# Reordering of the two layernorm variance chains across PSUM banks, engines and the per-period schedule

A Trainium2 kernel in raw Bass, reviewed for correctness before it was run.

## The reference

~~~python
import numpy as np
import jax
import jax.numpy as jnp
def _softmax(x, axis=-1):
    return jax.nn.softmax(x, axis=axis)
def _gelu(x):
    return jax.nn.gelu(x, approximate=True)
def _silu(x):
    return jax.nn.silu(x)
def _sigmoid(x):
    return jax.nn.sigmoid(x)
def _layernorm(x, axis=-1, eps=1e-05):
    m = jnp.mean(x, axis=axis, keepdims=True)
    v = jnp.var(x, axis=axis, keepdims=True)
    return (x - m) / jnp.sqrt(v + eps)
def _scatter_add(tgt, idx, src, axis=0):
    return tgt.at[idx].add(src)
def _segment_sum(src, seg, n):
    return jax.ops.segment_sum(src, seg, n)
kernel_name = 'mk_recurrent_d1_jaxref_r8_6560c7'
def setup_inputs(seed: int=0):
    np.random.seed(seed)
    _w = jnp.asarray
    def _L0_attn_setup():
        import jax, jax.numpy as jnp
        import numpy as np
        B, S, D, H, L, F = (4, 256, 128, 16, 8, 512)
        DH = D // H
        def _ln(x, g, b):
            m = jnp.mean(x, axis=-1, keepdims=True)
            v = jnp.mean((x - m) ** 2, axis=-1, keepdims=True)
            return (x - m) * jax.lax.rsqrt(v + 1e-05) * g + b
        def _phi(t):
            return jax.nn.elu(t) + 1.0
        key = jax.random.key(seed)
        ks = jax.random.split(key, 12)
        s = 0.02
        n = jax.random.normal
        return {'x': n(ks[0], (B, S, D), jnp.float32), 'Wq': n(ks[1], (L, D, D), jnp.float32) * s, 'bq': jnp.zeros((L, D), jnp.float32), 'Wk': n(ks[2], (L, D, D), jnp.float32) * s, 'bk': jnp.zeros((L, D), jnp.float32), 'Wv': n(ks[3], (L, D, D), jnp.float32) * s, 'bv': jnp.zeros((L, D), jnp.float32), 'Wo': n(ks[4], (L, D, D), jnp.float32) * s, 'bo': jnp.zeros((L, D), jnp.float32), 'g1': jnp.ones((L, D), jnp.float32), 'be1': jnp.zeros((L, D), jnp.float32), 'g2': jnp.ones((L, D), jnp.float32), 'be2': jnp.zeros((L, D), jnp.float32), 'W1': n(ks[5], (L, D, F), jnp.float32) * s, 'c1': jnp.zeros((L, F), jnp.float32), 'W2': n(ks[6], (L, F, D), jnp.float32) * s, 'c2': jnp.zeros((L, D), jnp.float32), 'gf': jnp.ones((D,), jnp.float32), 'bef': jnp.zeros((D,), jnp.float32)}
    _L0_attn_in = _L0_attn_setup()
    def _L0_ffn_setup():
        import jax, jax.numpy as jnp
        import numpy as np
        B, S, D, H, E = (64, 128, 128, 64, 8)
        EPS = 1e-05
        key = jax.random.key(seed)
        ks = jax.random.split(key, 8)
        x = jax.random.normal(ks[0], (B, S, D), jnp.float32)
        return {'x': x, 'ln_g': jnp.ones((D,), jnp.float32), 'ln_b': jnp.zeros((D,), jnp.float32), 'bn_g': jnp.ones((D,), jnp.float32), 'bn_b': jnp.zeros((D,), jnp.float32), 'bn_mean': jax.random.normal(ks[1], (D,), jnp.float32) * 0.01, 'bn_var': jnp.ones((D,), jnp.float32), 'Wr': jax.random.normal(ks[2], (D, E), jnp.float32) * 0.02, 'br': jnp.zeros((E,), jnp.float32), 'W_down': jax.random.normal(ks[3], (E, D, H), jnp.float32) * 0.02, 'b_down': jnp.zeros((E, H), jnp.float32), 'W_up': jax.random.normal(ks[4], (E, H, D), jnp.float32) * 0.02, 'b_up': jnp.zeros((E, D), jnp.float32)}
    _L0_ffn_in = _L0_ffn_setup()
    _d = {'L0_attn_x': _L0_attn_in['x'], 'L0_attn_Wq': _L0_attn_in['Wq'], 'L0_attn_bq': _L0_attn_in['bq'], 'L0_attn_Wk': _L0_attn_in['Wk'], 'L0_attn_bk': _L0_attn_in['bk'], 'L0_attn_Wv': _L0_attn_in['Wv'], 'L0_attn_bv': _L0_attn_in['bv'], 'L0_attn_Wo': _L0_attn_in['Wo'], 'L0_attn_bo': _L0_attn_in['bo'], 'L0_attn_g1': _L0_attn_in['g1'], 'L0_attn_be1': _L0_attn_in['be1'], 'L0_attn_g2': _L0_attn_in['g2'], 'L0_attn_be2': _L0_attn_in['be2'], 'L0_attn_W1': _L0_attn_in['W1'], 'L0_attn_c1': _L0_attn_in['c1'], 'L0_attn_W2': _L0_attn_in['W2'], 'L0_attn_c2': _L0_attn_in['c2'], 'L0_attn_gf': _L0_attn_in['gf'], 'L0_attn_bef': _L0_attn_in['bef'], 'L0_ffn_ln_g': _L0_ffn_in['ln_g'], 'L0_ffn_ln_b': _L0_ffn_in['ln_b'], 'L0_ffn_bn_g': _L0_ffn_in['bn_g'], 'L0_ffn_bn_b': _L0_ffn_in['bn_b'], 'L0_ffn_bn_mean': _L0_ffn_in['bn_mean'], 'L0_ffn_bn_var': _L0_ffn_in['bn_var'], 'L0_ffn_Wr': _L0_ffn_in['Wr'], 'L0_ffn_br': _L0_ffn_in['br'], 'L0_ffn_W_down': _L0_ffn_in['W_down'], 'L0_ffn_b_down': _L0_ffn_in['b_down'], 'L0_ffn_W_up': _L0_ffn_in['W_up'], 'L0_ffn_b_up': _L0_ffn_in['b_up']}
    _x0 = _d['L0_attn_x']
    _d['L0_attn_x'] = jax.random.normal(jax.random.fold_in(jax.random.key(seed), 1), (8, 512, 128), dtype=_x0.dtype)
    del _x0
    return _d
def reference(L0_attn_x, L0_attn_Wq, L0_attn_bq, L0_attn_Wk, L0_attn_bk, L0_attn_Wv, L0_attn_bv, L0_attn_Wo, L0_attn_bo, L0_attn_g1, L0_attn_be1, L0_attn_g2, L0_attn_be2, L0_attn_W1, L0_attn_c1, L0_attn_W2, L0_attn_c2, L0_attn_gf, L0_attn_bef, L0_ffn_ln_g, L0_ffn_ln_b, L0_ffn_bn_g, L0_ffn_bn_b, L0_ffn_bn_mean, L0_ffn_bn_var, L0_ffn_Wr, L0_ffn_br, L0_ffn_W_down, L0_ffn_b_down, L0_ffn_W_up, L0_ffn_b_up):
    def _L0_attn_ref(x, Wq, bq, Wk, bk, Wv, bv, Wo, bo, g1, be1, g2, be2, W1, c1, W2, c2, gf, bef):
        import jax, jax.numpy as jnp
        import numpy as np
        B, S, D, H, L, F = (4, 256, 128, 16, 8, 512)
        DH = D // H
        def _ln(x, g, b):
            m = jnp.mean(x, axis=-1, keepdims=True)
            v = jnp.mean((x - m) ** 2, axis=-1, keepdims=True)
            return (x - m) * jax.lax.rsqrt(v + 1e-05) * g + b
        def _phi(t):
            return jax.nn.elu(t) + 1.0
        b, s, d = x.shape
        def layer(h, p):
            wq, bq_, wk, bk_, wv, bv_, wo, bo_, g1_, be1_, g2_, be2_, w1, c1_, w2, c2_ = p
            q = _phi((h @ wq + bq_).reshape(b, s, H, DH))
            k = _phi((h @ wk + bk_).reshape(b, s, H, DH))
            v = (h @ wv + bv_).reshape(b, s, H, DH)
            kv = jnp.einsum('bshd,bshm->bhdm', k, v)
            z = 1.0 / (jnp.einsum('bshd,bhd->bsh', q, k.sum(axis=1)) + 1e-06)
            att = jnp.einsum('bshd,bhdm,bsh->bshm', q, kv, z).reshape(b, s, d)
            h = h + att @ wo + bo_
            h = _ln(h, g1_, be1_)
            y = jax.nn.gelu(h @ w1 + c1_, approximate=False) @ w2 + c2_
            return (_ln(h + y, g2_, be2_), None)
        params = (Wq, bq, Wk, bk, Wv, bv, Wo, bo, g1, be1, g2, be2, W1, c1, W2, c2)
        h, _ = jax.lax.scan(layer, x, params)
        return _ln(h, gf, bef)
    def _L0_ffn_ref(x, ln_g, ln_b, bn_g, bn_b, bn_mean, bn_var, Wr, br, W_down, b_down, W_up, b_up):
        import jax, jax.numpy as jnp
        import numpy as np
        B, S, D, H, E = (64, 128, 128, 64, 8)
        EPS = 1e-05
        mu = jnp.mean(x, axis=-1, keepdims=True)
        var = jnp.var(x, axis=-1, keepdims=True)
        z = (x - mu) * jax.lax.rsqrt(var + EPS) * ln_g + ln_b
        z_sent = jnp.mean(z, axis=1)
        z_bn = (z_sent - bn_mean) * jax.lax.rsqrt(bn_var + EPS) * bn_g + bn_b
        probs = jax.nn.softmax(z_bn @ Wr + br, axis=-1)
        idx = jnp.argmax(probs, axis=-1)
        gate = jnp.take_along_axis(probs, idx[:, None], axis=1)[:, 0]
        h = jax.nn.relu(jnp.einsum('bsd,bdh->bsh', z, W_down[idx]) + b_down[idx][:, None, :])
        y = jnp.einsum('bsh,bhd->bsd', h, W_up[idx]) + b_up[idx][:, None, :]
        return y * gate[:, None, None]
    x = L0_attn_x
    xn = _layernorm(x, axis=-1)
    s = _L0_attn_ref(xn, L0_attn_Wq, L0_attn_bq, L0_attn_Wk, L0_attn_bk, L0_attn_Wv, L0_attn_bv, L0_attn_Wo, L0_attn_bo, L0_attn_g1, L0_attn_be1, L0_attn_g2, L0_attn_be2, L0_attn_W1, L0_attn_c1, L0_attn_W2, L0_attn_c2, L0_attn_gf, L0_attn_bef)
    g = _silu(_L0_ffn_ref(xn, L0_ffn_ln_g, L0_ffn_ln_b, L0_ffn_bn_g, L0_ffn_bn_b, L0_ffn_bn_mean, L0_ffn_bn_var, L0_ffn_Wr, L0_ffn_br, L0_ffn_W_down, L0_ffn_b_down, L0_ffn_W_up, L0_ffn_b_up))
    x = x + s * g
    return x
_drawn_inputs = setup_inputs
def setup_inputs(seed=0):
    import zlib
    import numpy as np
    out = dict(_drawn_inputs(seed))
    spreads = {'L0_attn_bq': (0.0, 2.0),
     'L0_attn_bk': (0.0, 2.0),
     'L0_attn_bv': (0.0, 0.8),
     'L0_attn_bo': (0.0, 0.8),
     'L0_attn_g1': (1.0, 0.6),
     'L0_attn_be1': (0.0, 0.8),
     'L0_attn_g2': (1.0, 0.6),
     'L0_attn_be2': (0.0, 0.8),
     'L0_attn_c1': (0.0, 0.8),
     'L0_attn_c2': (0.0, 0.8),
     'L0_attn_gf': (1.0, 0.6),
     'L0_attn_bef': (0.0, 0.8),
     'L0_ffn_ln_g': (1.0, 0.6),
     'L0_ffn_ln_b': (0.0, 0.8),
     'L0_ffn_bn_g': (1.0, 0.6),
     'L0_ffn_bn_b': (0.0, 0.649),
     'L0_ffn_bn_var': (1.0, 0.6),
     'L0_ffn_br': (0.0, 0.8),
     'L0_ffn_b_down': (0.0, 0.8),
     'L0_ffn_b_up': (0.0, 0.8)}
    factors = {'L0_attn_Wq': 200.0,
     'L0_attn_Wk': 200.0,
     'L0_attn_Wv': 8.0,
     'L0_attn_Wo': 8.0,
     'L0_attn_W1': 8.0,
     'L0_attn_W2': 8.0,
     'L0_ffn_bn_mean': 8.0,
     'L0_ffn_Wr': 5.837,
     'L0_ffn_W_down': 8.0,
     'L0_ffn_W_up': 8.0}
    for name, (base, spread) in spreads.items():
        noise = np.random.default_rng([zlib.crc32(name.encode()), seed]).standard_normal(out[name].shape)
        drawn = base * np.exp(spread * noise) if base else spread * noise
        out[name] = jnp.asarray(drawn.astype(out[name].dtype))
    for name, factor in factors.items():
        out[name] = (out[name] * factor).astype(out[name].dtype)
    return out
~~~

## The kernel before

This version passed the check below.

Parts that the change does not touch are left out, as marked.

~~~python
import concourse.bass as bass
from concourse import mybir
from contextlib import ExitStack
P = 128
EPS = 1e-5
DEN_EPS = 1e-6
def build(nc, x, Wq, bq, Wk, bk, Wv, bv, Wo, bo, g1, be1, g2, be2, W1, c1, W2, c2, gf, bef,
          ln_g, ln_b, bn_g, bn_b, bn_mean, bn_var, Wr, br, W_down, b_down, W_up, b_up, out):
    F32 = mybir.dt.float32
    F32R = mybir.dt.float32r
    I32 = mybir.dt.int32
    ALU = mybir.AluOpType
    ACT = mybir.ActivationFunctionType
    AX = mybir.AxisListType
    SEQS, S, D = x.shape
    L = Wq.shape[0]
    F = W1.shape[2]
    FC = F // P
    DH = D // 16
    UNITS = L * SEQS
    TT = S // P
    E, _, HID = W_down.shape
# ... lines 23 to 25 left out
    with ExitStack() as ctx:
        def sb(name, shape, dt=F32):
            return ctx.enter_context(nc.sbuf_tensor(name, shape, dt))
        def ps(name, shape):
            return ctx.enter_context(nc.psum_tensor(name, shape, F32))
        def sem(name):
            return ctx.enter_context(nc.semaphore(name))
# ... lines 33 to 45 left out
        NVEC = 7 * L + FC * L + 6
        R_C1 = 7 * L
        R_FFN = R_C1 + FC * L
        cols = sb("cols", [P, NVEC])
        NLV = 7 + FC
# ... lines 51 to 123 left out
        KV_KSUM, KVT, KVO = small_ps[:, 0:P + 1], small_ps[:, 2 * P:3 * P], small_ps[:, 3 * P:4 * P]
        BIAS, COLB = small_ps[:, 0:2 * P], small_ps[:, 2 * P:2 * P + 8]
# ... lines 126 to 150 left out
        LOADS = 8 * 16
        ATT_STEPS, FFN_STEPS = 7, 7
# ... lines 153 to 256 left out
        def dve_fold_c1(dve, l, wait_free):
# ... lines 258 to 260 left out
            nc.vector.tensor_tensor(c1_f[:, :], colb[:, 1:1 + FC], lv_f[:, V_C1:V_C1 + FC],
                                    ALU.add).then_inc(s["c1_ready"], 1)
        def dve_fold_cb2(dve, l, wait_free):
            if wait_free:
                dve.wait_ge(s["sq2_s"], l * SEQS)
                dve.wait_ge(s["z2_s"], l * SEQS)
            nc.vector.tensor_copy(cb2[:, :], colb[:, 1 + FC:2 + FC]).then_inc(s["cb2_ready"], 1)
        def pe_fold_biases(pe, l, wait_free):
            pe.wait_ge(s["raw_loaded"], l * LOADS + LOADS)
# ... lines 270 to 309 left out
        with nc.Block() as block:
# ... lines 311 to 335 left out
            @block.gpsimd
            def _(pool):
                c = s["const_ready"]
                nc.gpsimd.memset(ident[:, :], 0.0).then_inc(c, 1)
                nc.gpsimd.memset(ones[:, :], 1.0).then_inc(c, 1)
                nc.gpsimd.memset(mean_f32[:, :], 1.0 / D).then_inc(c, 1)
                nc.gpsimd.memset(eps_col[:, :], EPS).then_inc(c, 1)
                nc.gpsimd.memset(neg1_col[:, :], -1.0).then_inc(c, 1)
                nc.gpsimd.memset(den_eps_col[:, :], DEN_EPS).then_inc(c, 1)
                nc.gpsimd.iota(expert_m8[:, :], pattern=[[1, E]], base=-E, channel_multiplier=0,
                               allow_small_or_imprecise_dtypes=True).then_inc(c, 1)
                pool.wait_ge(c, 7)
                nc.gpsimd.affine_select(out=ident[:, :], in_=ident[:, :], pattern=[[-1, P]], compare_op=ALU.not_equal,
                                        fill=1.0, base=0, channel_multiplier=1).then_inc(c, 1)
                nc.gpsimd.affine_select(out=head_mask[:, :], in_=ones[:, :], pattern=[[-DH, D // DH], [0, DH]],
                                        compare_op=ALU.is_ge, fill=0.0, base=0, channel_multiplier=1).then_inc(c, 1)
                pool.wait_ge(c, 9)
                nc.gpsimd.affine_select(out=head_mask[:, :], in_=head_mask[:, :], pattern=[[DH, D // DH], [0, DH]],
                                        compare_op=ALU.is_ge, fill=0.0, base=DH - 1, channel_multiplier=-1).then_inc(c, 1)
                nc.gpsimd.tensor_tensor(centre[:, :], ident[:, :], mean_f32[:, :], ALU.subtract).then_inc(c, 1)
                nc.gpsimd.memset(kv1[:, :, 2 * D:2 * D + 1], 1.0).then_inc(c, 1)
                nc.gpsimd.tensor_copy(mean_mat[:, :], mean_f32[:, :]).then_inc(c, 1)
            @block.scalar
            def _(act):
                act.wait_ge(s["const_ready"], 13)
                act.wait_ge(s["stats"], SEQS * TT)
                nc.scalar.activation(std_x[:, :], mv[:, :, 1], ACT.Sqrt, bias=eps_col[:, :]).then_inc(s["rstd_x"], 1)
                act.wait_ge(s["stats"], SEQS * TT + 2)
                nc.scalar.activation(t_x[:, :], t_x[:, :], ACT.Sqrt, bias=eps_col[:, :]).then_inc(s["rstd_x"], 1)
                act.wait_ge(s["cols_ready"], 1)
                nc.scalar.activation(bn_v[:, 0:1], cols[:, R_FFN + 5:R_FFN + 6], ACT.Sqrt, bias=eps_col[:, :]).then_inc(s["rstd_x"], 1)
                for b in range(SEQS):
                    act.wait_ge(s["zin_ps"], b + 1)
                    nc.scalar.activation(z_hi[:, b, :], kv_ps[b % 2][:, :, :], ACT.Identity).then_inc(s["zin_hi"], 1)
                    act.wait_ge(s["zff_ps"], b + 1)
                    nc.scalar.activation(zf_fm[:, b, :], up_ps[b % 2][:, :], ACT.Identity,
# ... lines 372 to 377 left out
                for b in range(SEQS):
                    act.wait_ge(s["eh_ps"], b + 1)
                    act.wait_ge(e_in[b % 2], 64 * (b // 2 + 1))
                    nc.scalar.activation(e_hid[:, b % 2, :], q_ps[0:HID, :] if b % 2 else att_ps[0:HID, :], ACT.Relu,
                                         bias=eb_down[:, b % 2:b % 2 + 1]).then_inc(s["eh"], 1)
                    act.wait_ge(s["ey"], b + 1)
                    nc.scalar.activation(gate_tm[:, b, :, :], e_y[:, b % 2, :], ACT.Silu,
                                         scale=gate_bc[:, b:b + 1]).then_inc(s["gated"], 1)
            @block.tensor
            def _(pe):
# ... lines 388 to 390 left out
                for b in range(SEQS):
                    pe.wait_ge(s["xn"], 8 * b + 8)
                    if b >= 2:
                        pe.wait_ge(s["state"], b - 1)
                    for t in range(TT):
                        last = nc.tensor.transpose(kv_ps[b % 2][:, t // 2, (t % 2) * P:(t % 2 + 1) * P],
# ... lines 397 to 405 left out
                pe.wait_ge(s["row_in"], 64)
                nc.tensor.matmul(down_ps[0:SEQS, 0:E], z_bn[:, :], wr_sb[:, :], start=True, stop=True).then_inc(s["logit_ps"], 1)
                pe.wait_ge(s["cols_ready"], 1)
                pe_fold_biases(pe, 0, False)
                pe.wait_ge(s["pmax_r"], 3)
                nc.tensor.matmul(down_ps[:, 0:SEQS], ones[0:SEQS, :], gate_d[:, :], start=True, stop=True).then_inc(s["gate_ps"], 1)
                pe.wait_ge(s["gate_bc_r"], 1)
                for b in range(SEQS):
# ... lines 414 to 424 left out
            def _(dve):
# ... lines 426 to 465 left out
                for b in range(SEQS):
                    if b >= 2:
                        dve.wait_ge(s["zff_ps"], b - 1)
                    for t in range(TT):
                        i = b * TT + t
                        nc.vector.tensor_scalar(xn_tm[:, b % 2, t * D:(t + 1) * D], x_tm[:, b, t, :], mv[:, i, 0:1],
                                                r_x[:, i:i + 1], ALU.subtract, ALU.mult).then_inc(s["xn"], 1)
                        nc.vector.tensor_scalar(zf_tm[:, b % 2, t * D:(t + 1) * D], x_tm[:, b, t, :], mv[:, i, 0:1],
                                                r_f[:, i:i + 1], ALU.subtract, ALU.mult).then_inc(s["xn"], 1)
                    if b >= 1:
                        c = b - 1
                        dve.wait_ge(s["zin_hi"], c + 1)
                        nc.vector.tensor_tensor(z_lo[:, c, :], kv_ps[c % 2][:, :, :], z_hi[:, c, :].bitcast(F32),
                                                ALU.subtract).then_inc(s["state"], 1)
                c = SEQS - 1
                dve.wait_ge(s["zin_hi"], c + 1)
                nc.vector.tensor_tensor(z_lo[:, c, :], kv_ps[c % 2][:, :, :], z_hi[:, c, :].bitcast(F32),
                                        ALU.subtract).then_inc(s["state"], 1)
                ch = s["bn_chain"]
                dve.wait_ge(s["rstd_x"], 3)
                nc.vector.reciprocal(bn_v[:, 1:2], bn_v[:, 0:1]).then_inc(ch, 1)
                dve.wait_ge(ch, 1)
                dve.wait_ge(s["zff"], SEQS)
                nc.vector.tensor_scalar(z_bn[:, :], zf_sum[:, :], 1.0 / S, None, ALU.mult).then_inc(ch, 1)
                dve.wait_ge(ch, 2)
                nc.vector.tensor_scalar(z_bn[:, :], z_bn[:, :], cols[:, R_FFN + 4:R_FFN + 5], bn_v[:, 1:2],
                                        ALU.subtract, ALU.mult).then_inc(ch, 1)
                dve.wait_ge(ch, 3)
                nc.vector.tensor_scalar(z_bn[:, :], z_bn[:, :], cols[:, R_FFN + 2:R_FFN + 3],
                                        cols[:, R_FFN + 3:R_FFN + 4], ALU.mult, ALU.add).then_inc(ch, 1)
                lgs = s["logit"]
                dve.wait_ge(s["logit_ps"], 1)
                nc.vector.tensor_tensor(lg[:, :], down_ps[0:SEQS, 0:E], br_bc[:, :], ALU.add).then_inc(lgs, 1)
                dve.wait_ge(lgs, 1)
                nc.vector.reduce_max(r_cols[:, 2:3], lg[:, :], AX.X).then_inc(lgs, 1)
                dve.wait_ge(lgs, 2)
                nc.vector.tensor_scalar(r_cols[:, 0:1], r_cols[:, 2:3], -1.0, None, ALU.mult).then_inc(lgs, 1)
                dve.wait_ge(s["softmax_e"], 1)
                nc.vector.reciprocal(r_cols[:, 3:4], r_cols[:, 1:2]).then_inc(lgs, 1)
                dve.wait_ge(lgs, 4)
                nc.vector.tensor_scalar(lg_e[:, :], lg_e[:, :], r_cols[:, 3:4], None, ALU.mult).then_inc(lgs, 1)
                dve.wait_ge(lgs, 5)
                pm = s["pmax_r"]
                nc.vector.reduce_max(r_cols[:, 4:5], lg_e[:, :], AX.X).then_inc(pm, 1)
                dve.wait_ge(pm, 1)
                nc.vector.tensor_scalar(gate_d[:, :], ident[0:SEQS, 0:SEQS], r_cols[:, 4:5], None, ALU.mult).then_inc(pm, 2)
                nc.vector.tensor_scalar(lg[:, :], lg_e[:, :], r_cols[:, 4:5], None, ALU.is_equal).then_inc(lgs, 1)
                dve.wait_ge(lgs, 6)
                nc.vector.tensor_tensor(lg[:, :], lg[:, :], expert_m8[:, :], ALU.mult).then_inc(lgs, 1)
                dve.wait_ge(lgs, 7)
                nc.vector.tensor_reduce(r_cols[:, 5:6], lg[:, :], AX.X, ALU.min).then_inc(lgs, 1)
                dve.wait_ge(lgs, 8)
                nc.vector.tensor_scalar(expert_i[:, :], r_cols[:, 5:6], float(E), None, ALU.add).then_inc(s["routed"], 1)
                dve_fold_att_biases(dve, 0, False)
                dve.wait_ge(s["attb_ready"], 5)
# ... lines 521 to 523 left out
                dve.wait_ge(s["gate_ps"], 1)
                nc.vector.tensor_copy(gate_bc[:, :], down_ps[:, 0:SEQS]).then_inc(s["gate_bc_r"], 1)
                for b in range(SEQS):
                    dve.wait_ge(s["ey_ps"], b + 1)
# ... lines 528 to 530 left out
                    nc.vector.tensor_tensor(e_y[:, b % 2, :].rearrange("p (t d) -> p t d", d=D),
                                            up_ps[b % 2][:, :].rearrange("p (t d) -> p t d", d=D),
                                            eb_up[:, b % 2, :].unsqueeze(1).to_broadcast([P, TT, D]),
                                            ALU.add).then_inc(s["ey"], 1)
        def three_pass(dst, w_hi, w_lo, a_hi, a_lo, start, stop):
            nc.tensor.matmul(dst, w_hi, a_hi, start=start, stop=False)
            nc.tensor.matmul(dst, w_lo, a_hi, start=False, stop=False)
            return nc.tensor.matmul(dst, w_hi, a_lo, start=False, stop=stop)
        def is_unit(u):
            return not isinstance(u, int) or 0 <= u < UNITS
        def after_first(u):
            return not isinstance(u, int) or u > 0
        def is_layer(l):
            return not isinstance(l, int) or l < L
        def pe_kv(pe, u, b):
            pe.wait_ge(s["state"], u + 1)
            if after_first(u):
                pe.wait_ge(s["kv_biased"], u * 2)
# ... lines 549 to 560 left out
                       True, True).then_inc(s["qproj"], 1)
        def pe_kv_ksum(pe, u):
            pe.wait_ge(s["kphi"], u + 1)
            if after_first(u):
                pe.wait_ge(s["kvo_sb"], u)
            for t in range(TT):
                last = nc.tensor.matmul(KV_KSUM, k_phi[:, t, :], kv1[:, t, D:2 * D + 1], start=(t == 0), stop=(t == TT - 1))
            last.then_inc(s["kv_ps"], 1)
        def pe_kv_transpose(pe, u):
            pe.wait_ge(s["kvblk"], u + 1)
            nc.tensor.transpose(KVT, kv_blk[:, :], ident[:, :]).then_inc(s["kvt_ps"], 1)
        def pe_kvo_den(pe, u):
            pe.wait_ge(s["kvt_sb"], u + 1)
            nc.tensor.matmul(KVO, kvT_blk[:, :], wo_c[:, :], start=True, stop=True).then_inc(s["kvo_ps"], 1)
            pe.wait_ge(s["qphi"], u + 1)
            if is_unit(u - 3):
                pe.wait_ge(s["lnv2_s"], u - 2)
            nc.tensor.matmul(up_ps[1][:, :], ksum_blk[:, :], q_phi[:, :], start=True, stop=True).then_inc(s["den_ps"], 1)
        def pe_att(pe, u, b):
            if after_first(u):
                pe.wait_ge(s["z1_s"], u)
            three_pass(att_ps[:, :], cg2_hi[:, :], cg2_lo[:, :], z_hi[:, b, :], z_lo[:, b, :], True, False)
            pe.wait_ge(s["kvo_sb"], u + 1)
            pe.wait_ge(s["qn"], u + 1)
            nc.tensor.matmul(att_ps[:, :], kvo[:, :], q_n[:, :], start=False, stop=True).then_inc(s["att_done"], 1)
        def pe_var1(pe, u):
            if is_unit(u - 1):
                pe.wait_ge(s["gelu"], u * FC - 1)
            pe.wait_ge(s["sq1hi_s"], u + 1)
            nc.tensor.matmul(up_ps[0][:, :], mean_mat[:, :], sq1_hi[:, :], start=True, stop=False)
            pe.wait_ge(s["sq1lo_s"], u + 1)
            nc.tensor.matmul(up_ps[0][:, :], mean_mat[:, :], sq1_lo[:, :], start=False, stop=True).then_inc(s["var1"], 1)
        def pe_var2(pe, u):
            if is_unit(u + 1):
                pe.wait_ge(s["gelu"], (u + 2) * FC)
            pe.wait_ge(s["sq2hi_s"], u + 1)
            nc.tensor.matmul(up_ps[1][:, :], mean_mat[:, :], sq2_hi[:, :], start=True, stop=False)
            pe.wait_ge(s["sq2lo_s"], u + 1)
            nc.tensor.matmul(up_ps[1][:, :], mean_mat[:, :], sq2_lo[:, :], start=False, stop=True).then_inc(s["var2"], 1)
        def pe_up(pe, u, b):
            pe.wait_ge(s["z1lo_s"], u + 1)
            if is_unit(u + 1):
                pe.wait_ge(s["den_sb"], u + 2)
            pe.wait_ge(s["lnv1_s"], u + 1)
            for j in range(FC):
                if j >= 2:
                    pe.wait_ge(s["gelu"], u * FC + j - 1)
                three_pass(up_ps[j % 2][:, :], w1_hi[:, j * P:(j + 1) * P], w1_lo[:, j * P:(j + 1) * P],
                           z1_hi[:, b % 2, :], z1_lo[:, b % 2, :], True, True).then_inc(s["up"], 1)
        def pe_down(pe, u, b):
            if after_first(u):
                pe.wait_ge(s["z2_s"], u)
            three_pass(down_ps[:, :], cg1_hi[:, :], cg1_lo[:, :], z1_hi[:, b % 2, :], z1_lo[:, b % 2, :], True, False)
            for j in range(FC):
                pe.wait_ge(s["hid_lo_s"], u * FC + j + 1)
                last = three_pass(down_ps[:, :], w2_hi[:, j, :], w2_lo[:, j, :], hid_hi[:, j, :], hid_lo[:, j, :],
                                  False, j == FC - 1)
            last.then_inc(s["down"], 1)
        def pe_period(pe, l, b):
            p = l * SEQS + b
            att, ffn, ln1, ln2, proj = is_unit(p), is_unit(p - 2), is_unit(p - 1), is_unit(p - 3), is_unit(p + 1)
            if ffn:
                if b == 2:
                    pe.wait_ge(s["w1_split"], l * 2 + 2)
                pe_up(pe, p - 2, b)
            if att:
                if b == SEQS - 1:
                    if is_layer(l + 1):
                        pe.wait_ge(s["attb_ready"], l * 5 + 10)
                pe_kv_ksum(pe, p)
            if ln1:
                pe_var1(pe, p - 1)
            if att:
                pe_kv_transpose(pe, p)
            if ln2:
                pe_var2(pe, p - 3)
            if proj:
                if b == SEQS - 1:
                    pe.wait_ge(s["wqkv_split"], l * 2 + 4)
                pe_kv(pe, p + 1, (b + 1) % SEQS)
            if att:
                if b == 0:
                    pe.wait_ge(s["wo_ready"], l + 1)
                pe_kvo_den(pe, p)
            if proj:
                pe_q(pe, p + 1, (b + 1) % SEQS)
            if ffn:
                if b == 2:
                    pe.wait_ge(s["ffnw_split"], l * 4 + 4)
                pe_down(pe, p - 2, b)
            if att:
# ... lines 652 to 655 left out
                pe_fold_biases(pe, l + 1, True)
        def act_period(act, l, b):
            p = l * SEQS + b
            att, ffn, ln1, ln2, proj = is_unit(p), is_unit(p - 2), is_unit(p - 1), is_unit(p - 3), is_unit(p + 1)
            u, v = p - 2, p - 3
            if ffn:
                if b == 2:
                    act.wait_ge(s["c1_ready"], l + 1)
                for j in range(FC):
                    act.wait_ge(s["up"], u * FC + j + 1)
                    if after_first(u):
                        act.wait_ge(s["hid_lo_s"], (u - 1) * FC + j + 1)
                    nc.scalar.activation(hid[:, j, :], up_ps[j % 2][:, :], ACT.Gelu,
                                         bias=c1_f[:, j:j + 1]).then_inc(s["gelu"], 1)
            nc.scalar.preload_act_table_set("natural_log_exp_and_others")
            if ln1:
                act.wait_ge(s["var1"], p)
                nc.scalar.activation(lnv1[:, :], up_ps[0][:, :], ACT.Ln, bias=eps_col[:, :]).then_inc(s["lnv1_s"], 1)
            if ln2:
                act.wait_ge(s["var2"], v + 1)
                nc.scalar.activation(lnv2[:, :], up_ps[1][:, :], ACT.Ln, bias=eps_col[:, :]).then_inc(s["lnv2_s"], 1)
            if ln1:
                act.wait_ge(s["lnv1_s"], p)
                if after_first(p - 1):
                    act.wait_ge(s["z1_s"], p - 1)
                nc.scalar.activation(rstd1[:, :], lnv1[:, :], ACT.Exp, scale=-0.5).then_inc(s["rstd1_s"], 1)
            if ln2:
                act.wait_ge(s["lnv2_s"], v + 1)
                if after_first(v):
                    act.wait_ge(s["z2_s"], v)
                nc.scalar.activation(rstd2[:, :], lnv2[:, :], ACT.Exp, scale=-0.5).then_inc(s["rstd2_s"], 1)
            if att:
                act.wait_ge(s["den_ps"], p + 1)
                nc.scalar.activation(den[:, :], up_ps[1][:, :], ACT.Ln, bias=den_eps_col[:, :]).then_inc(s["den_sb"], 1)
                act.wait_ge(s["den_sb"], p + 1)
                if after_first(p):
                    act.wait_ge(s["qn"], p)
                nc.scalar.activation(rden[:, :], den[:, :], ACT.Exp, scale=-1.0).then_inc(s["rden_s"], 1)
            if proj:
                act.wait_ge(s["kmin"], p + 2)
                if after_first(p + 1):
                    act.wait_ge(s["kphi"], p + 1)
                nc.scalar.activation(k_exp[:, :, :], k_min[:, :, :], ACT.Exp, bias=neg1_col[:, :]).then_inc(s["kexp"], 1)
                act.wait_ge(s["qmin"], p + 2)
                if after_first(p + 1):
                    act.wait_ge(s["qphi"], p + 1)
                nc.scalar.activation(q_exp[:, :], q_min[:, :], ACT.Exp).then_inc(s["qexp"], 1)
            nc.scalar.preload_act_table_set("gelu_and_others")
            if ffn:
# ... lines 705 to 707 left out
                if after_first(u):
                    act.wait_ge(s["sq2lo_s"], u)
                nc.scalar.activation(sq2[:, :], down_ps[:, :], ACT.Square, bias=cb2[:, :]).then_inc(s["sq2_s"], 1)
            if att:
                act.wait_ge(s["att_done"], p + 1)
                if b == 0:
                    act.wait_ge(s["cb1_ready"], l + 1)
                if after_first(p):
                    act.wait_ge(s["sq1lo_s"], p)
                nc.scalar.activation(sq1[:, :], att_ps[:, :], ACT.Square, bias=cb1[:, :]).then_inc(s["sq1_s"], 1)
        def dve_kv_bias(dve, u):
            if after_first(u):
                dve.wait_ge(s["kv_ps"], u)
            for i in range(2):
                dve.wait_ge(s["kvproj"], u * 2 + i + 1)
                nc.vector.tensor_tensor(kv1[:, 2 * i:2 * i + 2, 0:2 * D], kv_ps[i][:, :, :],
                                        bkv1_bc[:, :].unsqueeze(1).to_broadcast([P, 2, 2 * D]),
                                        ALU.add).then_inc(s["kv_biased"], 1)
            if after_first(u):
                dve.wait_ge(s["kexp"], u)
            dve.wait_ge(s["kv_biased"], u * 2 + 2)
            nc.vector.tensor_scalar(k_min[:, :, :], kv1[:, :, 0:D], 1.0, None, ALU.min).then_inc(s["kmin"], 1)
        def dve_q_min(dve, u):
            dve.wait_ge(s["qproj"], u + 1)
            if after_first(u):
                dve.wait_ge(s["qexp"], u)
            nc.vector.tensor_scalar(q_min[:, :], q_ps[:, :], bq_f[:, 0:1], 0.0, ALU.add, ALU.min).then_inc(s["qmin"], 1)
        def dve_phi(dve, u):
            dve.wait_ge(s["kexp"], u + 1)
            nc.vector.tensor_scalar(k_exp[:, :, :], k_exp[:, :, :], -1.0, 1.0, ALU.add, ALU.add).then_inc(s["kexpm1"], 1)
            dve.wait_ge(s["kexpm1"], u + 1)
            nc.vector.tensor_tensor(k_phi[:, :, :], k_exp[:, :, :], kv1[:, :, 0:D], ALU.max).then_inc(s["kphi"], 1)
            dve.wait_ge(s["qexp"], u + 1)
            nc.vector.tensor_scalar(q_exp[:, :], q_exp[:, :], -1.0, 1.0, ALU.add, ALU.add).then_inc(s["qexpm1"], 1)
            dve.wait_ge(s["qexpm1"], u + 1)
            if after_first(u):
                dve.wait_ge(s["qn"], u)
            nc.vector.scalar_tensor_tensor(q_phi[:, :], q_ps[:, :], bq_f[:, 1:2], q_exp[:, :],
                                           ALU.add, ALU.max).then_inc(s["qphi"], 1)
        def dve_blocks(dve, u):
            dve.wait_ge(s["kv_ps"], u + 1)
            if after_first(u):
                dve.wait_ge(s["den_ps"], u)
            nc.vector.tensor_scalar(ksum_blk[:, :], head_mask[:, :], KV_KSUM[:, D:D + 1], None, ALU.mult).then_inc(s["ksumblk"], 1)
            nc.vector.tensor_tensor(kv_blk[:, :], KV_KSUM[:, 0:D], head_mask[:, :], ALU.mult).then_inc(s["kvblk"], 1)
        def dve_kvt(dve, u):
            dve.wait_ge(s["kvt_ps"], u + 1)
            if after_first(u):
                dve.wait_ge(s["kvo_ps"], u)
            nc.vector.tensor_copy(kvT_blk[:, :], KVT).then_inc(s["kvt_sb"], 1)
        def dve_kvo(dve, u):
            dve.wait_ge(s["kvo_ps"], u + 1)
            if after_first(u):
                dve.wait_ge(s["att_done"], u)
            nc.vector.tensor_copy(kvo[:, :], KVO).then_inc(s["kvo_sb"], 1)
        def dve_period(dve, l, b):
            p = l * SEQS + b
            att, ffn, ln1, ln2, proj = is_unit(p), is_unit(p - 2), is_unit(p - 1), is_unit(p - 3), is_unit(p + 1)
            u, v = p - 2, p - 3
            fold = is_layer(l + 1)
            folded = not isinstance(l, int) or 0 < l < L
            if ln1:
                dve.wait_ge(s["sq1_s"], p)
                if after_first(p - 1):
                    dve.wait_ge(s["var1"], p - 1)
                nc.vector.tensor_copy(sq1_hi[:, :], sq1[:, :]).then_inc(s["sq1hi_s"], 1)
            if b == 0 and folded:
                dve_split_cg2(dve, l, True)
            if b == 2 and folded:
                dve_split_ffn(dve, l, True)
            if ffn:
                if after_first(u):
                    dve.wait_ge(s["down"], u)
                for j in range(FC):
                    dve.wait_ge(s["gelu"], u * FC + j + 1)
                    nc.vector.tensor_copy(hid_hi[:, j, :], hid[:, j, :]).then_inc(s["hid_hi_s"], 1)
            if att:
                dve_blocks(dve, p)
                dve_kvt(dve, p)
            if proj:
                dve_kv_bias(dve, p + 1)
            if ln1:
                dve.wait_ge(s["rstd1_s"], p)
                if after_first(p - 1):
                    dve.wait_ge(s["z1lo_s"], p - 1)
                nc.vector.scalar_tensor_tensor(z1[:, :], att_ps[:, :], cb1[:, :], rstd1[:, :],
                                               ALU.add, ALU.mult).then_inc(s["z1_s"], 1)
                dve.wait_ge(s["z1_s"], p)
                if is_unit(p - 3):
                    dve.wait_ge(s["down"], p - 2)
                nc.vector.tensor_copy(z1_hi[:, (b - 1) % 2, :], z1[:, :]).then_inc(s["z1hi_s"], 1)
            if att and b == 0 and folded:
                nc.vector.tensor_copy(cb1[:, :], colb[:, 0:1]).then_inc(s["cb1_ready"], 1)
            if att:
                dve_kvo(dve, p)
            if ln2:
                dve.wait_ge(s["rstd2_s"], v + 1)
                if after_first(v):
                    dve.wait_ge(s["state"], v + SEQS)
                nc.vector.scalar_tensor_tensor(z2[:, :], down_ps[:, :], cb2[:, :], rstd2[:, :],
                                               ALU.add, ALU.mult).then_inc(s["z2_s"], 1)
                dve.wait_ge(s["z2_s"], v + 1)
                nc.vector.tensor_copy(z_hi[:, (b - 3) % SEQS, :], z2[:, :]).then_inc(s["z2hi_s"], 1)
            if b == 2 and folded:
                dve_fold_cb2(dve, l, True)
            if proj:
                dve_q_min(dve, p + 1)
            if att:
                dve.wait_ge(s["rden_s"], p + 1)
                nc.vector.tensor_tensor(q_n[:, :], q_phi[:, :], rden[:, :], ALU.mult).then_inc(s["qn"], 1)
            if proj:
                dve_phi(dve, p + 1)
            if b == 1 and folded:
                dve_fold_c1(dve, l, True)
                dve_split_w1(dve, l, True)
            if b == SEQS - 3 and fold:
                dve_fold_att_first(dve, l + 1, True)
                dve_fold_ffn_first(dve, l + 1, True)
            if b == SEQS - 2 and fold:
                dve_split_wqkv(dve, l + 1, True)
            if b == SEQS - 1 and fold and att:
                dve_fold_wo(dve, l + 1, True)
            if ffn:
                dve.wait_ge(s["sq2_s"], u + 1)
                if after_first(u):
                    dve.wait_ge(s["var2"], u)
                nc.vector.tensor_copy(sq2_hi[:, :], sq2[:, :]).then_inc(s["sq2hi_s"], 1)
            if b == SEQS - 2 and fold:
                dve_fold_att_biases(dve, l + 1, True)
        def pool_period(pool, l, b):
            p = l * SEQS + b
            ffn, ln1, ln2 = is_unit(p - 2), is_unit(p - 1), is_unit(p - 3)
            u, v = p - 2, p - 3
            if ln1:
                pool.wait_ge(s["sq1hi_s"], p)
                if after_first(p - 1):
                    pool.wait_ge(s["var1"], p - 1)
                nc.gpsimd.tensor_tensor(sq1_lo[:, :], sq1[:, :], sq1_hi[:, :].bitcast(F32),
                                        ALU.subtract).then_inc(s["sq1lo_s"], 1)
            if ffn:
                if after_first(u):
                    pool.wait_ge(s["down"], u)
                for j in range(FC):
                    pool.wait_ge(s["hid_hi_s"], u * FC + j + 1)
                    nc.gpsimd.tensor_tensor(hid_lo[:, j, :], hid[:, j, :], hid_hi[:, j, :].bitcast(F32),
                                            ALU.subtract).then_inc(s["hid_lo_s"], 1)
            if ln1:
                pool.wait_ge(s["z1hi_s"], p)
                nc.gpsimd.tensor_tensor(z1_lo[:, (b - 1) % 2, :], z1[:, :], z1_hi[:, (b - 1) % 2, :].bitcast(F32),
                                        ALU.subtract).then_inc(s["z1lo_s"], 1)
            if ln2:
                pool.wait_ge(s["z2hi_s"], v + 1)
                nc.gpsimd.tensor_tensor(z_lo[:, (b - 3) % SEQS, :], z2[:, :], z_hi[:, (b - 3) % SEQS, :].bitcast(F32),
                                        ALU.subtract).then_inc(s["state"], 1)
            if ffn:
                pool.wait_ge(s["sq2hi_s"], u + 1)
                if after_first(u):
                    pool.wait_ge(s["var2"], u)
                nc.gpsimd.tensor_tensor(sq2_lo[:, :], sq2[:, :], sq2_hi[:, :].bitcast(F32),
                                        ALU.subtract).then_inc(s["sq2lo_s"], 1)
        with nc.Block() as block:
            def all_periods(eng, period):
# ... lines 870 to 889 left out
            @block.gpsimd
            def _(pool):
                all_periods(pool, pool_period)
            @block.tensor
# ... lines 894 to 909 left out
        with nc.Block() as block:
            @block.gpsimd
            def _(pool):
                f = s["fin"]
                nc.gpsimd.tensor_scalar(fold_cg2[:, :], ident[:, :], layer_vecs[:, L, V_G2P:V_G2P + 1], None,
                                        ALU.mult).then_inc(f, 1)
                nc.gpsimd.tensor_scalar(be2_bc[:, :], ones[:, :], layer_vecs[:, L, V_BE2P:V_BE2P + 1], None,
                                        ALU.mult).then_inc(f, 1)
                pool.wait_ge(f, 2)
                nc.gpsimd.tensor_copy(g_hi[:, :], fold_cg2[:, :]).then_inc(f, 1)
                pool.wait_ge(f, 3)
                nc.gpsimd.tensor_tensor(g_lo[:, :], fold_cg2[:, :], g_hi[:, :].bitcast(F32), ALU.subtract).then_inc(f, 1)
            @block.tensor
            def _(pe):
# ... lines 924 to 937 left out
            def _(act):
                for b in range(SEQS):
                    act.wait_ge(s["fstd"], 3 + TT * (b + 1))
                    nc.scalar.activation(f_std[:, b * TT:(b + 1) * TT], f_mv[:, b * TT:(b + 1) * TT, 1], ACT.Sqrt,
                                         bias=eps_col[:, :]).then_inc(s["frstd"], 1)
            @block.vector
            def _(dve):
# ... lines 945 to 949 left out
                for b in range(SEQS + 1):
                    if b < SEQS:
                        dve.wait_ge(s["htm_ps"], b + 1)
                        nc.vector.tensor_tensor(h_tm[:, b % 4], up_ps[b % 2][:, :].rearrange("p (t d) -> p t d", d=D),
                                                bkv1_bc[:, 0:P].unsqueeze(1).to_broadcast([P, TT, D]),
                                                ALU.add).then_inc(s["htm"], 1)
                        dve.wait_ge(s["htm"], b + 1)
                        for t in range(TT):
# ... lines 958 to 961 left out
                    if b >= 1:
# ... lines 963 to 970 left out
                        for t in range(TT):
                            i = c * TT + t
                            nc.vector.tensor_scalar(y[:, t, :], h_tm[:, c % 4, t, :], f_mv[:, i, 0:1], f_r[:, i:i + 1],
                                                    ALU.subtract, ALU.mult).then_inc(s["z1hi_s"], 1)
                        dve.wait_ge(s["z1hi_s"], UNITS + TT * (c + 1))
                        nc.vector.tensor_tensor(y, y, gf_bc[:, :].unsqueeze(1).to_broadcast([P, TT, D]), ALU.mult).then_inc(s["z2hi_s"], 1)
                        dve.wait_ge(s["z2hi_s"], UNITS + 3 * c + 1)
                        nc.vector.tensor_tensor(y, y, bef_bc[:, :].unsqueeze(1).to_broadcast([P, TT, D]), ALU.add).then_inc(s["z2hi_s"], 1)
                        dve.wait_ge(s["z2hi_s"], UNITS + 3 * c + 2)
                        nc.vector.tensor_tensor(y, y, gate_tm[:, c], ALU.mult).then_inc(s["z2hi_s"], 1)
                        dve.wait_ge(s["z2hi_s"], UNITS + 3 * c + 3)
                        nc.vector.tensor_tensor(y, y, x_tm[:, c], ALU.add).then_inc(s["out_sent"], 1)
            @block.sync
            def _(sp):
# ... lines 985 to 989 left out
NAMES = ("x", "Wq", "bq", "Wk", "bk", "Wv", "bv", "Wo", "bo", "g1", "be1", "g2", "be2", "W1", "c1", "W2", "c2",
         "gf", "bef")
FFN_NAMES = ("ln_g", "ln_b", "bn_g", "bn_b", "bn_mean", "bn_var", "Wr", "br", "W_down", "b_down", "W_up", "b_up")
def kernel(**inputs):
# ... lines 994 to 998 left out
    for name in [f"L0_attn_{n}" for n in NAMES] + [f"L0_ffn_{n}" for n in FFN_NAMES]:
        a = np.ascontiguousarray(inputs[name])
        arrays[f"in_{name}"] = a
        args.append(nc.dram_tensor(f"in_{name}", a.shape, mybir.dt.from_np(a.dtype), kind="ExternalInput").ap())
    shape = inputs["L0_attn_x"].shape
    out = nc.dram_tensor("out_y", shape, mybir.dt.float32, kind="ExternalOutput").ap()
# ... lines 1005 to 1008 left out
~~~

## The change

The change shortens the critical path of each pipelined period. The second layernorm's variance now goes first and uses `up_ps[0]`, which GELU frees one step earlier. The first layernorm's variance moves to `up_ps[1]`, ahead of the attention denominator. The low half of `sq1` moves from GpSimd to the Vector engine. The Vector order is interleaved so that z2, k-min, z1, z_hi, q-min and the `kvo` copy fill each other's waits.

~~~diff
--- before.py
+++ after.py
@@ -572,37 +572,36 @@
         def pe_kvo_den(pe, u):
             pe.wait_ge(s["kvt_sb"], u + 1)
             nc.tensor.matmul(KVO, kvT_blk[:, :], wo_c[:, :], start=True, stop=True).then_inc(s["kvo_ps"], 1)
             pe.wait_ge(s["qphi"], u + 1)
-            if is_unit(u - 3):
-                pe.wait_ge(s["lnv2_s"], u - 2)
+            if is_unit(u - 1):
+                pe.wait_ge(s["lnv1_s"], u)
             nc.tensor.matmul(up_ps[1][:, :], ksum_blk[:, :], q_phi[:, :], start=True, stop=True).then_inc(s["den_ps"], 1)
         def pe_att(pe, u, b):
             if after_first(u):
                 pe.wait_ge(s["z1_s"], u)
             three_pass(att_ps[:, :], cg2_hi[:, :], cg2_lo[:, :], z_hi[:, b, :], z_lo[:, b, :], True, False)
             pe.wait_ge(s["kvo_sb"], u + 1)
             pe.wait_ge(s["qn"], u + 1)
             nc.tensor.matmul(att_ps[:, :], kvo[:, :], q_n[:, :], start=False, stop=True).then_inc(s["att_done"], 1)
+        def pe_var2(pe, u):
+            if is_unit(u + 1):
+                pe.wait_ge(s["gelu"], (u + 2) * FC - 1)
+            pe.wait_ge(s["sq2lo_s"], u + 1)
+            nc.tensor.matmul(up_ps[0][:, :], mean_mat[:, :], sq2_hi[:, :], start=True, stop=False)
+            nc.tensor.matmul(up_ps[0][:, :], mean_mat[:, :], sq2_lo[:, :], start=False, stop=True).then_inc(s["var2"], 1)
         def pe_var1(pe, u):
             if is_unit(u - 1):
-                pe.wait_ge(s["gelu"], u * FC - 1)
-            pe.wait_ge(s["sq1hi_s"], u + 1)
-            nc.tensor.matmul(up_ps[0][:, :], mean_mat[:, :], sq1_hi[:, :], start=True, stop=False)
+                pe.wait_ge(s["gelu"], u * FC)
             pe.wait_ge(s["sq1lo_s"], u + 1)
-            nc.tensor.matmul(up_ps[0][:, :], mean_mat[:, :], sq1_lo[:, :], start=False, stop=True).then_inc(s["var1"], 1)
-        def pe_var2(pe, u):
-            if is_unit(u + 1):
-                pe.wait_ge(s["gelu"], (u + 2) * FC)
-            pe.wait_ge(s["sq2hi_s"], u + 1)
-            nc.tensor.matmul(up_ps[1][:, :], mean_mat[:, :], sq2_hi[:, :], start=True, stop=False)
-            pe.wait_ge(s["sq2lo_s"], u + 1)
-            nc.tensor.matmul(up_ps[1][:, :], mean_mat[:, :], sq2_lo[:, :], start=False, stop=True).then_inc(s["var2"], 1)
+            nc.tensor.matmul(up_ps[1][:, :], mean_mat[:, :], sq1_hi[:, :], start=True, stop=False)
+            nc.tensor.matmul(up_ps[1][:, :], mean_mat[:, :], sq1_lo[:, :], start=False, stop=True).then_inc(s["var1"], 1)
         def pe_up(pe, u, b):
             pe.wait_ge(s["z1lo_s"], u + 1)
             if is_unit(u + 1):
                 pe.wait_ge(s["den_sb"], u + 2)
-            pe.wait_ge(s["lnv1_s"], u + 1)
+            if is_unit(u - 2):
+                pe.wait_ge(s["lnv2_s"], u - 1)
             for j in range(FC):
                 if j >= 2:
                     pe.wait_ge(s["gelu"], u * FC + j - 1)
                 three_pass(up_ps[j % 2][:, :], w1_hi[:, j * P:(j + 1) * P], w1_lo[:, j * P:(j + 1) * P],
@@ -627,14 +626,14 @@
                 if b == SEQS - 1:
                     if is_layer(l + 1):
                         pe.wait_ge(s["attb_ready"], l * 5 + 10)
                 pe_kv_ksum(pe, p)
+            if ln2:
+                pe_var2(pe, p - 3)
+            if att:
+                pe_kv_transpose(pe, p)
             if ln1:
                 pe_var1(pe, p - 1)
-            if att:
-                pe_kv_transpose(pe, p)
-            if ln2:
-                pe_var2(pe, p - 3)
             if proj:
                 if b == SEQS - 1:
                     pe.wait_ge(s["wqkv_split"], l * 2 + 4)
                 pe_kv(pe, p + 1, (b + 1) % SEQS)
@@ -667,24 +666,24 @@
                         act.wait_ge(s["hid_lo_s"], (u - 1) * FC + j + 1)
                     nc.scalar.activation(hid[:, j, :], up_ps[j % 2][:, :], ACT.Gelu,
                                          bias=c1_f[:, j:j + 1]).then_inc(s["gelu"], 1)
             nc.scalar.preload_act_table_set("natural_log_exp_and_others")
+            if ln2:
+                act.wait_ge(s["var2"], v + 1)
+                nc.scalar.activation(lnv2[:, :], up_ps[0][:, :], ACT.Ln, bias=eps_col[:, :]).then_inc(s["lnv2_s"], 1)
             if ln1:
                 act.wait_ge(s["var1"], p)
-                nc.scalar.activation(lnv1[:, :], up_ps[0][:, :], ACT.Ln, bias=eps_col[:, :]).then_inc(s["lnv1_s"], 1)
+                nc.scalar.activation(lnv1[:, :], up_ps[1][:, :], ACT.Ln, bias=eps_col[:, :]).then_inc(s["lnv1_s"], 1)
             if ln2:
-                act.wait_ge(s["var2"], v + 1)
-                nc.scalar.activation(lnv2[:, :], up_ps[1][:, :], ACT.Ln, bias=eps_col[:, :]).then_inc(s["lnv2_s"], 1)
+                act.wait_ge(s["lnv2_s"], v + 1)
+                if after_first(v):
+                    act.wait_ge(s["z2_s"], v)
+                nc.scalar.activation(rstd2[:, :], lnv2[:, :], ACT.Exp, scale=-0.5).then_inc(s["rstd2_s"], 1)
             if ln1:
                 act.wait_ge(s["lnv1_s"], p)
                 if after_first(p - 1):
                     act.wait_ge(s["z1_s"], p - 1)
                 nc.scalar.activation(rstd1[:, :], lnv1[:, :], ACT.Exp, scale=-0.5).then_inc(s["rstd1_s"], 1)
-            if ln2:
-                act.wait_ge(s["lnv2_s"], v + 1)
-                if after_first(v):
-                    act.wait_ge(s["z2_s"], v)
-                nc.scalar.activation(rstd2[:, :], lnv2[:, :], ACT.Exp, scale=-0.5).then_inc(s["rstd2_s"], 1)
             if att:
                 act.wait_ge(s["den_ps"], p + 1)
                 nc.scalar.activation(den[:, :], up_ps[1][:, :], ACT.Ln, bias=den_eps_col[:, :]).then_inc(s["den_sb"], 1)
                 act.wait_ge(s["den_sb"], p + 1)
@@ -722,8 +721,9 @@
                 dve.wait_ge(s["kvproj"], u * 2 + i + 1)
                 nc.vector.tensor_tensor(kv1[:, 2 * i:2 * i + 2, 0:2 * D], kv_ps[i][:, :, :],
                                         bkv1_bc[:, :].unsqueeze(1).to_broadcast([P, 2, 2 * D]),
                                         ALU.add).then_inc(s["kv_biased"], 1)
+        def dve_k_min(dve, u):
             if after_first(u):
                 dve.wait_ge(s["kexp"], u)
             dve.wait_ge(s["kv_biased"], u * 2 + 2)
             nc.vector.tensor_scalar(k_min[:, :, :], kv1[:, :, 0:D], 1.0, None, ALU.min).then_inc(s["kmin"], 1)
@@ -731,13 +731,16 @@
             dve.wait_ge(s["qproj"], u + 1)
             if after_first(u):
                 dve.wait_ge(s["qexp"], u)
             nc.vector.tensor_scalar(q_min[:, :], q_ps[:, :], bq_f[:, 0:1], 0.0, ALU.add, ALU.min).then_inc(s["qmin"], 1)
-        def dve_phi(dve, u):
+        def dve_k_phi(dve, u, between=None):
             dve.wait_ge(s["kexp"], u + 1)
             nc.vector.tensor_scalar(k_exp[:, :, :], k_exp[:, :, :], -1.0, 1.0, ALU.add, ALU.add).then_inc(s["kexpm1"], 1)
+            if between:
+                between()
             dve.wait_ge(s["kexpm1"], u + 1)
             nc.vector.tensor_tensor(k_phi[:, :, :], k_exp[:, :, :], kv1[:, :, 0:D], ALU.max).then_inc(s["kphi"], 1)
+        def dve_q_phi(dve, u):
             dve.wait_ge(s["qexp"], u + 1)
             nc.vector.tensor_scalar(q_exp[:, :], q_exp[:, :], -1.0, 1.0, ALU.add, ALU.add).then_inc(s["qexpm1"], 1)
             dve.wait_ge(s["qexpm1"], u + 1)
             if after_first(u):
@@ -770,8 +773,11 @@
                 dve.wait_ge(s["sq1_s"], p)
                 if after_first(p - 1):
                     dve.wait_ge(s["var1"], p - 1)
                 nc.vector.tensor_copy(sq1_hi[:, :], sq1[:, :]).then_inc(s["sq1hi_s"], 1)
+                dve.wait_ge(s["sq1hi_s"], p)
+                nc.vector.tensor_tensor(sq1_lo[:, :], sq1[:, :], sq1_hi[:, :].bitcast(F32),
+                                        ALU.subtract).then_inc(s["sq1lo_s"], 1)
             if b == 0 and folded:
                 dve_split_cg2(dve, l, True)
             if b == 2 and folded:
                 dve_split_ffn(dve, l, True)
@@ -785,39 +791,46 @@
                 dve_blocks(dve, p)
                 dve_kvt(dve, p)
             if proj:
                 dve_kv_bias(dve, p + 1)
+            if ln2:
+                dve.wait_ge(s["rstd2_s"], v + 1)
+                if after_first(v):
+                    dve.wait_ge(s["state"], v + SEQS)
+                nc.vector.scalar_tensor_tensor(z2[:, :], down_ps[:, :], cb2[:, :], rstd2[:, :],
+                                               ALU.add, ALU.mult).then_inc(s["z2_s"], 1)
+            if proj:
+                dve_k_min(dve, p + 1)
             if ln1:
                 dve.wait_ge(s["rstd1_s"], p)
                 if after_first(p - 1):
                     dve.wait_ge(s["z1lo_s"], p - 1)
                 nc.vector.scalar_tensor_tensor(z1[:, :], att_ps[:, :], cb1[:, :], rstd1[:, :],
                                                ALU.add, ALU.mult).then_inc(s["z1_s"], 1)
+            if ln2:
+                dve.wait_ge(s["z2_s"], v + 1)
+                nc.vector.tensor_copy(z_hi[:, (b - 3) % SEQS, :], z2[:, :]).then_inc(s["z2hi_s"], 1)
+            if proj:
+                dve_q_min(dve, p + 1)
+            if ln1:
                 dve.wait_ge(s["z1_s"], p)
                 if is_unit(p - 3):
                     dve.wait_ge(s["down"], p - 2)
                 nc.vector.tensor_copy(z1_hi[:, (b - 1) % 2, :], z1[:, :]).then_inc(s["z1hi_s"], 1)
             if att and b == 0 and folded:
                 nc.vector.tensor_copy(cb1[:, :], colb[:, 0:1]).then_inc(s["cb1_ready"], 1)
-            if att:
-                dve_kvo(dve, p)
-            if ln2:
-                dve.wait_ge(s["rstd2_s"], v + 1)
-                if after_first(v):
-                    dve.wait_ge(s["state"], v + SEQS)
-                nc.vector.scalar_tensor_tensor(z2[:, :], down_ps[:, :], cb2[:, :], rstd2[:, :],
-                                               ALU.add, ALU.mult).then_inc(s["z2_s"], 1)
-                dve.wait_ge(s["z2_s"], v + 1)
-                nc.vector.tensor_copy(z_hi[:, (b - 3) % SEQS, :], z2[:, :]).then_inc(s["z2hi_s"], 1)
             if b == 2 and folded:
                 dve_fold_cb2(dve, l, True)
-            if proj:
-                dve_q_min(dve, p + 1)
             if att:
                 dve.wait_ge(s["rden_s"], p + 1)
+                if after_first(p):
+                    dve.wait_ge(s["att_done"], p)
                 nc.vector.tensor_tensor(q_n[:, :], q_phi[:, :], rden[:, :], ALU.mult).then_inc(s["qn"], 1)
             if proj:
-                dve_phi(dve, p + 1)
+                dve_k_phi(dve, p + 1, (lambda: dve_kvo(dve, p)) if att else None)
+                dve_q_phi(dve, p + 1)
+            elif att:
+                dve_kvo(dve, p)
             if b == 1 and folded:
                 dve_fold_c1(dve, l, True)
                 dve_split_w1(dve, l, True)
             if b == SEQS - 3 and fold:
@@ -837,14 +850,8 @@
         def pool_period(pool, l, b):
             p = l * SEQS + b
             ffn, ln1, ln2 = is_unit(p - 2), is_unit(p - 1), is_unit(p - 3)
             u, v = p - 2, p - 3
-            if ln1:
-                pool.wait_ge(s["sq1hi_s"], p)
-                if after_first(p - 1):
-                    pool.wait_ge(s["var1"], p - 1)
-                nc.gpsimd.tensor_tensor(sq1_lo[:, :], sq1[:, :], sq1_hi[:, :].bitcast(F32),
-                                        ALU.subtract).then_inc(s["sq1lo_s"], 1)
             if ffn:
                 if after_first(u):
                     pool.wait_ge(s["down"], u)
                 for j in range(FC):
~~~

## The check

The check is the build for the chip, then a run in the instruction-level simulator with its race detector on. The run must end, and the outputs must be finite and agree with the reference within bounds. The ways it can end:

A. it passes
B. a data race: two accesses to the same memory (SBUF, PSUM or DRAM) that nothing orders, a PSUM bank conflict among them
C. a semaphore race: a wait that different increments can meet, or an increment or clear that is not ordered with a wait and can change what the wait sees
D. deadlock or hang: instructions wait on each other for ever, whether the build finds the cycle, the simulator stops, or the run times out
E. NaN or inf turns up in an output or on the way
F. wrong values: finite, but they differ from the reference by more than the check allows
G. a read of memory that was never written or still holds another tile's data, or an access out of bounds
H. the build refuses the kernel: no space, an operand or instruction that the hardware rules do not allow, or a check of the builder such as low-precision accumulation
I. the chip stops the program with an error

## The review, before the run

Let p be the period. It handles attention of p, LN1 of p-1, FFN of p-2, LN2 of p-3 and the projection of p+1. A per-unit semaphore reads u+1 once unit u is done.

**`up_ps[0]`, the place deserving the least trust.** The PE order is up j=0, up j=2, `pe_var2(p-3)`.
- Up j=0 overwrites the variance of unit p-4. `wait_ge(s["lnv2_s"], u - 1)` with u=p-2 asks for p-3, which is exactly unit p-4.
- The guard `is_unit(u - 2)` drops that wait for u=0 and u=1. At u=1 the last reader is GELU j=2 of unit 0. PE already waited for `gelu` 4 in `pe_var1(1)` one period earlier. At u=0 the main loop has not used the bank yet.
- Up j=2 waits for GELU j=0, as before.
- `pe_var2` waits for `(u + 2) * FC - 1` = 4(p-1)-1, which is GELU j=2 of unit p-2.
- In the last period (p=66) that guard is off. PE had already waited for `z2_s` 63 in `pe_down(63)`, and z2 of unit 62 follows its Ln read.

**`up_ps[1]`.** The order is up j=1, up j=3, `pe_var1(p-1)`, den(p).
- Up j=1 waits for `den_sb` u+2 = p, the denominator of p-1.
- At p=65 there is no denominator, and the old `lnv1_s` wait is gone. `z1lo_s` 64 still follows lnv1, rstd1, z1 and z1_hi of unit 63.
- `pe_var1` waits for `gelu` 4(p-1), which is j=3 of unit p-2. At p=1 the guard is off, but `sq1lo_s` 1 follows `att_done`, `qn`, `rden_s` and `den_sb`.
- den(p) waits for `lnv1_s` p, which is unit p-1.
- ACT now reads var2 from bank 0 and var1 from bank 1, matching the writers.

**`sq1_lo` on the Vector engine.** The wait for `sq1hi_s` p covers the read after write. The preceding `var1` p-1 wait protects both halves from PE's reads. Each unit still gives one `sq1lo_s` increment, now from a single different engine. ACT's wait before rewriting `sq1` has the same count. Vector already produces `z_lo` with the same subtraction form. Waiting only on the low half in either variance is enough, because low follows high.

**`kvo` and `q_n`.** `q_n` now precedes `dve_kvo`, whose `att_done` wait used to protect it. The added `att_done` p wait replaces that cover. In the `small_ps` bank, KVO stays live longer. The next shown writer, `pe_kv_ksum(p+1)`, waits for `kvo_sb` p+1. `pe_att` also waits for `kvo_sb`, and the bias fold appears to follow it in the partly hidden lines.

**Other reused buffers.**
- z2 still waits for `state` v+8, and `pe_down` waits for `z2_s`.
- z1 waits for `z1lo_s` p-1.
- z1_hi waits for `z1_s` and for `down` p-2.
- The `cb1` rewrite stays after the `z1_s` wait, and `cb2` stays after z2.
- k_min keeps its `kexp` and `kv_biased` waits. q_phi keeps its `qn` wait.

**Deadlock.**
- var2 needs only last period's `sq2lo_s` and this period's GELU.
- var1 needs `sq1_lo`, the first Vector work of the period.
- `kvproj` follows var1, and rstd2 follows both variances; neither needs later Vector work.
- q projection needs `kvt_sb` and lnv1, both earlier than q_min.
- All precede the Vector waits on them.
- PE's down needs z2 and `hid_lo`; sq2 follows it, and sq2_hi comes after sq2.
- GpSimd waits for z1hi and then z2hi, both produced in the period.

No cycle was found.

**Edges.** The values in `wqkv_split` and the `and att` guard point to a shared period with l=-1, b=7. There `between` is None. At p=63 `elif att` still runs `dve_kvo`. The lambda is called at once, so its p is right. A hidden direct call of `dve_phi` would break the build, but the structure suggests none.

**Numerics.** The arithmetic is unchanged.

Chances: A 90%, B 4%, C 1%, D 2%, E 0.5%, F 1%, G 0.5%, H 0.8%, I 0.2%.
Forecast: A.

## The result

The version passed the check.

## An earlier try

An earlier version of this change deadlocked:

~~~text
DeadlockException: Deadlock detected!
simulate(): machine quiescent with 39 timeline(s) still parked — deadlock:
  core 0 I-1614: parked on DeviceAcquire { device: Engine { engine: PE, component: WAIT_STAGE }, role: OTHER, parts: DeviceParts { mask: 65535, mode: 0 } }
  core 0 I-1614: parked on SemWait { wait: SyncWait { sync_type: semaphore, id: 188, ant_name: Some("lnv2_s"), wait_mode: sem_ge_imm, wait_value: Some(1), wait_reg: None }, receive_overhead_ns: 29 }
  core 0 I-1615: parked on DeviceAcquire { device: Engine { engine: PE, component: WAIT_STAGE }, role: OTHER, parts: DeviceParts { mask: 65535, mode: 0 } }
  core 0 I-1616: parked on DeviceAcquire { device: Engine { engine: PE, component: WAIT_STAGE }, role: OTHER, parts: DeviceParts { mask: 65535, mode: 0 } }
  core 0 I-1617: parked on DeviceAcquire { device: Engine { engine: PE, component: WAIT_STAGE }, role: OTHER, parts: DeviceParts { mask: 65535, mode: 0 } }
  core 0 I-1618: parked on DeviceAcquire { device: Engine { engine: PE, component: WAIT_STAGE }, role: OTHER, parts: DeviceParts { mask: 65535, mode: 0 } }
[cut]
~~~

From that version to this one:

~~~diff
--- before.py
+++ after.py
@@ -593,20 +593,20 @@
             if is_unit(u - 1):
                 pe.wait_ge(s["gelu"], u * FC)
             pe.wait_ge(s["sq1lo_s"], u + 1)
             nc.tensor.matmul(up_ps[1][:, :], mean_mat[:, :], sq1_hi[:, :], start=True, stop=False)
             nc.tensor.matmul(up_ps[1][:, :], mean_mat[:, :], sq1_lo[:, :], start=False, stop=True).then_inc(s["var1"], 1)
         def pe_up(pe, u, b):
             pe.wait_ge(s["z1lo_s"], u + 1)
             if is_unit(u + 1):
                 pe.wait_ge(s["den_sb"], u + 2)
-            if after_first(u):
-                pe.wait_ge(s["lnv2_s"], u)
+            if is_unit(u - 2):
+                pe.wait_ge(s["lnv2_s"], u - 1)
             for j in range(FC):
                 if j >= 2:
                     pe.wait_ge(s["gelu"], u * FC + j - 1)
                 three_pass(up_ps[j % 2][:, :], w1_hi[:, j * P:(j + 1) * P], w1_lo[:, j * P:(j + 1) * P],
                            z1_hi[:, b % 2, :], z1_lo[:, b % 2, :], True, True).then_inc(s["up"], 1)
         def pe_down(pe, u, b):
             if after_first(u):
                 pe.wait_ge(s["z2_s"], u)
             three_pass(down_ps[:, :], cg1_hi[:, :], cg1_lo[:, :], z1_hi[:, b % 2, :], z1_lo[:, b % 2, :], True, False)
~~~

## Which parts matter

Each of these was run through the same check:

- the change without its part at lines 576 to 599 (from `if is_unit(u - 3):`) of the kernel before: failed with a data race ("PsumBankConflict: PSUM bank conflict (core 0): Activation READ(up_ps1) and the earlier PE WRITE(up_ps1) both use PSUM bank 6, partitions 0-31, and nothing orders them: the earlier instruction is PE instruction #178 and engine Activation is only synchronized with PE instructions through #164. Two engines may not access one 2048-byte PSUM bank within the same 32-partition quadrant at the same time, reads included and whether or not their bytes overlap (here partitions 0-127 on PE and 0-127 on Activation): the bank is one single-ported RAM per partition and")
- the change without its part at lines 671 to 686 (from `if ln1:`) of the kernel before: produced NaN or inf ("NonfiniteError: dt.float32@up_ps0_set:[[512, 128], [1, 512]]_acted has 35375 nan elements, 53.97796630859375%")

## Why

The change swaps which PSUM bank each variance uses. Safety then rests on writer, reader and next writer of each bank agreeing. Let p be the period. FFN handles unit p-2, LN1 unit p-1 and LN2 unit p-3.

**`up_ps[0]` and the count in `pe_up`.** The last variance in this bank before `pe_up(p-2)` belongs to unit p-4, and ACT took its Ln in period p-1. With u = p-2, `pe.wait_ge(s["lnv2_s"], u - 1)` asks for p-3 increments, so the last one is unit p-4's.

The earlier try shows the small slip. It waited for `pe.wait_ge(s["lnv2_s"], u)`, which is unit p-3.
- In `pe_period`, PE runs `pe_up(pe, p - 2, b)` first and `pe_var2(pe, p - 3)` later.
- In `act_period`, the GELUs come first and the Ln into `lnv2` follows, after `act.wait_ge(s["var2"], v + 1)`.
- The first period with the wait is p=3, where u=1 and the value is 1. The tool shows PE parked on `lnv2_s` with `wait_value: Some(1)`.

PE was therefore waiting for an ACT increment that needs `up` and `var2` from matmuls further down PE's own stream. One less in the count, and the guard `is_unit(u - 2)`, cleared it.

**Both halves of the swap.** With the PE part at 576–599 left out, PE still wrote var1 to `up_ps[0]`, while ACT read var1 from `up_ps[1]`. PE's denominator matmul also writes `up_ps[1]`. Besides `kvt_sb` and `qphi`, the restored `pe_kvo_den` waited for `lnv2_s` alone, which in this run follows ACT's read of `up_ps[0]` and not its `lnv1` read of this bank, and it had not even that wait while `is_unit(u - 3)` was false. The detector reported an ACT read of `up_ps1` against an unordered PE write.

The denominator of unit 1 fits that report. The gap from #164 to #178 is fourteen; KVO and the denominator would be the last two. That leaves twelve for `pe_kv`, whose body is partly left out, so the identification stays open. The full change has `pe.wait_ge(s["lnv1_s"], u)`, which puts ACT's read of unit p-1 before denominator p.

With the ACT part at 671–686 left out, ACT took the Ln of `up_ps[0]` after `var1`, although PE had put var1 in `up_ps[1]`. The tool found 35375 NaN elements out of 128 × 512 in the Ln's output from `up_ps0`. In period 1 no variance has yet been written to `up_ps[0]`: `pe_var2` starts at p=3 and `pe_up` at p=2. Ln of signed leftovers from the first block would explain the share, but the run does not print the bank's contents.

**`sq1_lo` on the Vector engine.** The low half reads what the preceding copy wrote. `dve.wait_ge(s["sq1hi_s"], p)` orders them. `dve.wait_ge(s["var1"], p - 1)` keeps both halves from being rewritten under PE. Of the two halves, `pe_var1` waits for `sq1lo_s` alone, which covers both because the low half follows the high half. Dropping the `sq1hi_s` wait would leave a read after write on one engine unordered (not run).

**`q_n`.** It now precedes `dve_kvo`, and the new `dve.wait_ge(s["att_done"], p)` orders it after PE's last read. The `sq1_s` p wait at the top of the period implies the same order, since ACT waits for `att_done` p before that Square. The added wait is thus probably not the only cover (not run without it).

**Not settled.** The two runs remove whole parts, so they show that the PE and ACT halves need each other. They do not show that each single wait is needed. No run isolates the Vector reordering.

## On a chip

A simulator pass does not show a chip run. By the Trainium skill's PSUM page, two engines on one bank and quadrant at once raise an error and can corrupt data, so the waits around `up_ps[0]` and `up_ps[1]` matter there too. Its VectorE page says the drain between two consecutive Vector instructions does not make a read after write safe and that a semaphore does; the code has that wait in `dve.wait_ge(s["sq1hi_s"], p)`; no chip run is shown.

## The review in hindsight

The forecast was right. The deciding step was the count "with u=p-2 asks for p-3, which is exactly unit p-4", done together with PE's order inside the period. That is the place the earlier try got wrong by one, and the review named `up_ps[0]` as least trusted. It also matched readers to writers ("ACT now reads var2 from bank 0 and var1 from bank 1"), the agreement that both left-out runs break.

Two small weaknesses remain. The deadlock list leaves out the `lnv2_s` wait in `pe_up`, although a wait there on a result of the same period closes a cycle, as the earlier try shows; the count stands only in the bank section. The statement that the `att_done` wait "replaces that cover" is fair, but `sq1_s` p already gives the same order through ACT, so that wait carries less weight than the review suggests.

## What to carry to other kernels

When a pipelined kernel moves a value to another PSUM bank, change the writer, the reader and the wait of the bank's next writer together; either half alone failed here, once as a bank conflict and once as NaN. Recompute the wait's count from the unit that last occupied the bank, because stages with different lags need different counts. Then check that the increment waited for does not depend on work further down the waiting engine's own stream: one count too many there was a deadlock.
